# A change to a kernel

A Trainium2 kernel in raw Bass. Each change is traced through the code before it is run; then its result is given, and at the end why.

## The inputs

From the reference program:

~~~python
kernel_name = 'mk_decoder_preln_d1_seqx_r4_f5f559'
~~~

The reference program's inputs, by name, type and shape:

~~~text
x: float32 [4, 512, 512]
ctx_2048: float32 [4, 512, 512]
L0_attn_Wq: float32 [512, 2048]
L0_attn_bq: float32 [2048]
L0_attn_Wk: float32 [512, 2048]
L0_attn_bk: float32 [2048]
L0_attn_Wv: float32 [512, 2048]
L0_attn_bv: float32 [2048]
L0_attn_Wo: float32 [2048, 512]
L0_attn_bo: float32 [512]
L0_xattn_gamma: float32 []
L0_ffn_w1: float32 [1365, 512]
L0_ffn_w3: float32 [1365, 512]
L0_ffn_w2: float32 [512, 1365]
~~~

## The kernel

This version passes the check below. Parts that the changes do not touch are left out, as marked.

~~~python
from collections import namedtuple
from contextlib import ExitStack
import concourse.bass as bass
from concourse import mybir
F32 = mybir.dt.float32
F32R = mybir.dt.float32r
I32 = mybir.dt.int32
ACT = mybir.ActivationFunctionType
ALU = mybir.AluOpType
AX = mybir.AxisListType.X
P = 128
B, T, C = 4, 512, 512
CK = C // P
TJ = T // P
NH, HG = 16, 4
GROUPS = NH // HG
PB = 2
PASSES = B // PB
EPS = 1e-5
SCALE_A = float(P) ** -0.5
XH, XD = 8, 64
SCALE_X = float(XD) ** -0.5
HID = int(2 * C * 4 / 3)
HC = -(-HID // P)
# ... lines 25 to 27 left out
WS = HID * C // WP // GROUPS
assert WP * WS * GROUPS == HID * C
# ... lines 30 to 32 left out
TERNARY = 3 * HID * C // WP // WT
# ... lines 34 to 36 left out
def attention_tiles():
    for i in range(PB):
        for c in range(CK):
            yield "G", 0, i, c
    for p in range(PASSES):
        for g in range(GROUPS):
            for c in range(CK):
                for i in range(PB):
                    yield "M", p, g, c, i
                if p == PASSES - 1 and c == 1 and g:
                    yield "T", g - 1, 0
                if p == PASSES - 1 and c == 2:
                    yield "V", g
            if p == PASSES - 1 and g:
                yield "T", g - 1, 1
        for j in range(GROUPS):
            for c in range(CK):
                yield "Y", p, j, 0, c
            for c in range(CK):
                for hp in range(2):
                    yield "R", p, j, c, hp
            for c in range(CK):
                yield "Y", p, j, 1, c
            if j == GROUPS - 1 and p + 1 < PASSES:
# ... lines 61 to 66 stand in the diff
    for n, key in enumerate(attention_tiles()):
        early = key[0] == "M" and key[1] == PASSES - 1 or key[0] in "TV" or key[:4] == ("Y", PASSES - 1, 0, 0)
        allowed = range(RING_A - 1 if early else RING_A)
        pick = min(allowed, key=lambda i: -1 if held[i] is None else held[i])
        tiles.append((pick, held[pick]))
# ... lines 72 to 77 stand in the diff
Mem = namedtuple("Mem", "x1d kd vd qst kh kl vts pe_x pxh pxl x2 s t r ring")
PLACES = (0, 1, 2, 3, 4, 5, 8, 6, 7)
FIRST_STEP = (-2, 6, 15, 24)
def early_step(g, place):
    order = PLACES if g in (1, 2) else range(2 * CK)
    if place not in order:
        return None
    n = FIRST_STEP[g] + order.index(place)
    return n if n >= 0 else None
RSTD_STEPS = 1 + 12
X1_STEPS = RSTD_STEPS + 2
def early_prep(h):
    return 2 if h == 1 else 0
def newton_step(dve, link, y, tmp, v, k):
    if k == 0:
# ... lines 93 to 103 left out
def three_passes(pe, out, wh, wl, xh, xl, start, stop, shared=False):
    pe.matmul(out, wh, xh, start=start, stop=False, skip_group_check=shared)
    pe.matmul(out, wh, xl, start=False, stop=False, skip_group_check=shared)
    return pe.matmul(out, wl, xh, start=False, stop=stop, skip_group_check=shared)
def decoder_block(nc, x, ctx, wk, wq, wo, wvt, bk, bq, bv_col, bo, gamma, w1t, w3t, w2t, out):
    x1_dram = nc.dram_tensor("x1_scratch", [B, T, C], F32, kind="Internal").ap()
    stat_dram = nc.dram_tensor("stat_scratch", [B, T, 2], F32, kind="Internal").ap()
    wq_dram = [nc.dram_tensor(f"ternary_scratch{w}", list(v.shape), F32, kind="Internal").ap()
               for w, v in enumerate((w1t, w3t, w2t))]
    w_flat = [v.rearrange("a b -> (a b)").rearrange("(p n) -> p n", p=WP) for v in (w1t, w3t, w2t)]
    wq_flat = [v.rearrange("a b -> (a b)").rearrange("(p n) -> p n", p=WP) for v in wq_dram]
    stack = ExitStack()
    with stack:
        def sem(name):
            return stack.enter_context(nc.semaphore(name))
        s = {}
# ... lines 120 to 126 stand in the diff
            "st_out0", "st_out1", "st_out2", "st_out3", "x2_out", "x2_back", "row_sum", "row_q",
            "w_abs_in0", "w_abs_in1", "w_abs_in2", "w_raw0", "w_raw1", "w_raw2", "w_abs", "w_sum", "w_q", "w_pad", "w_low",
            "w_stored0", "w_stored1", "w_stored2",
            "x1d_in0", "x1d_in1", "kd_in0", "kd_in1", "vd_in", "gam_in", "w_in", "w2_in", "x2_in", "x2_kept", "r_half", "u0_ready", "u1_ready", "u0_free", "u1_free", "gh2", "gl2", "y_ready", "st_in", "xq", "qh", "ql", "kh", "kl", "vth",
            "s_ready", "s_free", "t_ready", "t_free", "r_ready", "r_free",
            "xmx", "xrinv", "xpn", "pxh", "x3n", "x3h", "link_b",
            "tanh", "gate_sp", "gate_dve", "gate_pool", "y", "y_out",
        ):
            s[name] = sem("s_" + name)
        ident = stack.enter_context(nc.sbuf_tensor("ident", [P, P], F32))
        wsum = stack.enter_context(nc.sbuf_tensor("wsum", [P, 3, GROUPS], F32))
        wmean = stack.enter_context(nc.sbuf_tensor("wmean", [P, 3], F32))
        wthr = stack.enter_context(nc.sbuf_tensor("wthr", [P, 2, 3], F32))
        wscale = stack.enter_context(nc.sbuf_tensor("wscale", [P, 1], F32))
        bst = stack.enter_context(nc.sbuf_tensor("bst", [P, PB, TJ, 6], F32))
        mvar = stack.enter_context(nc.sbuf_tensor("mvar", [P, PB, TJ, 2], F32))
# ... lines 143 to 148 left out
        bank = [stack.enter_context(nc.psum_tensor(f"bank{i}", [P, 512], F32)) for i in range(8)]
# ... lines 150 to 155 left out
        def region():
            mem, used = ExitStack(), [0]
            def put(name, at, shape, dt=F32):
                if at > used[0]:
                    mem.enter_context(nc.sbuf_tensor(name + "_gap", [P, (at - used[0]) // 4], F32))
# ... lines 161 to 163 left out
                used[0] = at + size
                return mem.enter_context(nc.sbuf_tensor(name, shape, dt))
# ... lines 166 to 169 left out
        bst_b = stack.enter_context(nc.sbuf_tensor("bst_b", [P, TJ, 6], F32))
        mv_b = stack.enter_context(nc.sbuf_tensor("mv_b", [P, TJ, 2], F32))
        rstd_b, ntmp_b, nvar_b = (stack.enter_context(nc.sbuf_tensor(n, [P, TJ], F32)) for n in ("rstd_b", "ntmp_b", "nvar_b"))
        KB = 1024
        mem, put = region()
        gh, gl = [None] * PB, [None] * PB
        for i in range(PB):
            gh[i], gl[i] = put(f"gh_{i}", 16 * i * KB, [P, CK, C], F32R), put(f"gl_{i}", (16 * i + 8) * KB, [P, CK, C], F32R)
        raw_a, raw_b = put("raw_a", 32 * KB, [P, CK, 512]), put("raw_b", 40 * KB, [P, CK, 512])
        ph, pl = put("ph", 48 * KB, [P, PB, TJ, C], F32R), put("pl", 64 * KB, [P, PB, TJ, C], F32R)
        wah, wal = put("wah", 80 * KB, [P, CK, 512], F32R), put("wal", 88 * KB, [P, CK, 512], F32R)
        wbh, wbl = put("wbh", 96 * KB, [P, CK, 512], F32R), put("wbl", 104 * KB, [P, CK, 512], F32R)
        ptf = put("ptf", 112 * KB, [P, GROUPS, 2, 512])
        pth, ptl = put("pth", 128 * KB, [P, 2, 512], F32R), put("ptl", 132 * KB, [P, 2, 512], F32R)
        yh, yl = put("yh", 136 * KB, [P, PB, CK, C], F32R), put("yl", 152 * KB, [P, PB, CK, C], F32R)
        rh, rl = put("rh", 168 * KB, [P, CK, 2, 512], F32R), put("rl", 184 * KB, [P, CK, 2, 512], F32R)
        xacc = put("xacc", 200 * KB, [P, PB, TJ, C])
# ... lines 187 to 196 left out
        xnf = [put(f"xnf{i}", (16 + 8 * i) * KB, [P, TJ, C]) for i in range(PB)]
        mem.close()
        mem, put = region()
        early = Mem(
            kd=put("e_kd", 120 * KB, [P, 2, C]), x1d=put("e_x1d", 124 * KB, [P, 2, C]), vd=put("e_vd", 128 * KB, [P, C]), qst=put("e_qst", 160 * KB, [P, 2, C], F32R),
            kh=put("e_kh", 164 * KB, [P, 2, C], F32R), kl=put("e_kl", 172 * KB, [P, 2, C], F32R),
            vts=put("e_vts", 176 * KB, [P, 4, CK, P], F32R), pe_x=put("e_pe_x", 184 * KB, [P, 4, C]),
            pxl=put("e_pxl", 192 * KB, [P, CK, C], F32R), x2=put("e_x2", 200 * KB, [P, TJ, C]),
            pxh=put("e_pxh", 208 * KB, [P, CK, C], F32R),
# ... lines 206 to 208 left out
        x2back = put("x2back", 112 * KB, [P, TJ, C])
# ... lines 210 to 212 left out
        vd, th = put("vd", 43 * KB, [P, C]), put("th", 45 * KB, [P, T])
        x2 = put("x2", 48 * KB, [P, TJ, C])
        vts = put("vts", 56 * KB, [P, 4, CK, P], F32R)
        pe_x = put("pe_x", 64 * KB, [P, 4, C])
        pxh, pxl = put("pxh", 72 * KB, [P, CK, C], F32R), put("pxl", 80 * KB, [P, CK, C], F32R)
        x2res = put("x2res", 88 * KB, [P, TJ, C])
        x1d, kd = put("x1d", 96 * KB, [P, 2, C]), put("kd", 100 * KB, [P, 2, C])
        qst, kh = put("qst", 104 * KB, [P, 2, C], F32R), put("kh", 108 * KB, [P, 2, C], F32R)
        x3h, x3l = put("x3h", 112 * KB, [P, CK, T], F32R), put("x3l", 120 * KB, [P, CK, T], F32R)
        kl = put("kl", 128 * KB, [P, 2, C], F32R)
        uu, gf = put("uu", 132 * KB, [P, T]), put("gf", 134 * KB, [P, T])
        gth, gtl = put("gth", 136 * KB, [P, HC, T], F32R), put("gtl", 158 * KB, [P, HC, T], F32R)
        w2 = put("w2", 180 * KB, [P, HC, C], F32R)
# ... lines 226 to 229 left out
        def a_bank(u):
            return bank[A_BANK[u][0]]
# ... lines 232 to 273 left out
        def t_p(b, h, q):
            if b == 0:
                return 4 * h + q
            return b * T_TILES - V_TILES + 4 * h + q + sum(values_step(v) < 4 * (h + 1) + q for v in range(0, XH, 2))
# ... lines 278 to 293 left out
        def sp_head(sp, m, b, h):
# ... lines 295 to 302 left out
            for half in range(2):
                part = slice(XD * half, XD * (half + 1))
                sp.dma_start(m.x1d[part, slot, :], rows(x1_dram, b)[XD * h:XD * (h + 1), :]).then_inc(s[f"x1d_in{slot}"], 16)
                sp.dma_start(m.kd[part, slot, :], rows(ctx, b)[XD * h:XD * (h + 1), :]).then_inc(s[f"kd_in{slot}"], 16)
        def sp_values_early(sp, h):
            if h:
                sp.wait_ge(s["a_ready"], A["V", h // 2 - 1] + 1)
            else:
                sp.wait_ge(s["a_ready"], A["R", PASSES - 2, GROUPS - 1, CK - 1, 1] + 1)
# ... lines 312 to 337 left out
        def sp_x2_kept(sp):
            sp.wait_ge(s["a_ready"], A["Y", PASSES - 1, GROUPS - 1, 1, CK - 1] + 1)
# ... lines 340 to 347 left out
        def sp_w13(sp, w):
            if w == 0:
                sp.wait_ge(s["a_ready"], A["M", PASSES - 1, GROUPS - 1, CK - 1, PB - 1] + 1)
# ... lines 351 to 356 left out
        def stage_b_sp(sp):
            p = PASSES - 1
            sp_w13(sp, 1)
            sp.wait_ge(s["a_ready"], A["R", p, GROUPS - 1, CK - 1, 1] + 1)
# ... lines 361 to 382 left out
        def pe_vt(pe, m, b, h):
# ... lines 384 to 386 left out
            for c in range(CK):
                mm = pe.transpose(tb[:, c * P:(c + 1) * P], m.vd[:, c * P:(c + 1) * P], ident[:])
            mm.then_inc(s["t_ready"], 1)
# ... lines 390 to 392 left out
        def pe_pt(pe, m, b, h, q):
# ... lines 394 to 396 left out
            for c in range(CK):
                mm = pe.transpose(tb[:, c * P:(c + 1) * P], m.pe_x[:, q, c * P:(c + 1) * P], ident[:])
            mm.then_inc(s["t_ready"], 1)
# ... lines 400 to 407 left out
        def pe_ret(pe, m, b, h, half):
# ... lines 409 to 412 left out
            cols = slice(2 * P * half, 2 * P * (half + 1))
            for c in range(CK):
                lhs = m.vts[:, h % 4, c, :]
                pe.matmul(m.r[:, cols], lhs, m.pxh[:, c, cols], start=c == 0, stop=False)
                mm = pe.matmul(m.r[:, cols], lhs, m.pxl[:, c, cols], start=False, stop=c == CK - 1)
            mm.then_inc(s["r_ready"], 1)
        def pe_up(pe, f, piece):
# ... lines 420 to 426 left out
            for cols in (slice(0, T // 2), slice(T // 2, T)) if piece == 0 else (slice(0, T),):
                if piece == 0:
                    pe.wait_ge(s["t_free"], t_x3(f, cols.stop // P))
                for c in range(CK):
                    lhs = w13[:, w, c, i * P:i * P + m]
                    pe.matmul(u_bank[w][0:m, cols], lhs, x3h[:, c, cols], start=c == 0, stop=False)
                    mm = pe.matmul(u_bank[w][0:m, cols], lhs, x3l[:, c, cols], start=False, stop=c == CK - 1)
            mm.then_inc(s[f"u{w}_ready"], 1)
        def pe_down(pe, f, t, chunks=range(HC)):
# ... lines 436 to 441 left out
            for i in chunks:
# ... lines 443 to 446 left out
                mm = pe.matmul(y_bank[t % 2][:], gtl[0:k, i, t * P:(t + 1) * P], w2[0:k, i, :], start=False, stop=i == HC - 1)
            if HC - 1 in chunks:
                mm.then_inc(s["y_ready"], 1)
        def pe_x3(pe, b, t):
# ... lines 451 to 453 left out
            for c in range(CK):
                mm = pe.transpose(tb[:, c * P:(c + 1) * P], pe_x[:, t, c * P:(c + 1) * P], ident[:])
            mm.then_inc(s["t_ready"], 1)
# ... lines 457 to 502 left out
        def act_prep(act, m, b, h):
# ... lines 504 to 507 left out
            act.activation(m.kh[:, slot, :], m.kd[:, slot, :], ACT.Copy).then_inc(s["kh"], 1)
            act.wait_ge(s["xq"], n + 1)
            act.activation(m.qst[:, slot, :], m.x1d[:, slot, :], ACT.Copy).then_inc(s["qh"], 1)
# ... lines 511 to 513 left out
        def act_vt(act, m, b, h):
            tb, high, low = v_tile(m, b, h)
            act.wait_ge(s["t_ready"], t_v(b, h) + 1)
            act.activation(high, tb, ACT.Copy).then_inc(s["vth"], 1)
        def act_px(act, m, b, h, q):
            tb = m.t[t_p(b, h, q) % 2][:].rearrange("p (c n) -> p c n", n=P)
            act.wait_ge(s["t_ready"], t_p(b, h, q) + 1)
            act.activation(m.pxh[:, :, q * P:(q + 1) * P], tb, ACT.Copy).then_inc(s["pxh"], 1)
# ... lines 522 to 533 left out
        def act_gate(act, f, piece):
            i, w = piece // 2, piece % 2
            m = chunk_rows(i)
            if w:
                act.wait_ge(s["u1_free"], 1 + f * HC + i + 1)
                act.activation(gth[0:m, i, :], gf[0:m, :], ACT.Copy).then_inc(s["gh2"], 1)
        def act_x3(act, b, t):
            tb = x3_bank(b, t)[:].rearrange("p (c n) -> p c n", n=P)
            act.wait_ge(s["t_ready"], t_x3(b, t) + 1)
            act.activation(x3h[:, :, t * P:(t + 1) * P], tb, ACT.Copy).then_inc(s["x3h"], 1)
# ... lines 544 to 576 left out
        def dve_q(dve, m, b, h):
# ... lines 578 to 581 left out
            dve.tensor_scalar(m.x1d[:, slot, :], m.x1d[:, slot, :], stx[:, h, 0:1], stx[:, h, 1:2],
                              ALU.subtract, ALU.mult).then_inc(s["xq"], 1)
        def dve_vt(dve, m, b, h):
            tb, high, low = v_tile(m, b, h)
            dve.wait_ge(s["vth"], (b - 1) * V_TILES + (h // 2 + 1))
            dve.tensor_tensor(low, tb, high.bitcast(F32), ALU.subtract).then_inc(s["t_free"], 1)
        def dve_px(dve, m, b, h, q):
            tb = m.t[t_p(b, h, q) % 2][:].rearrange("p (c n) -> p c n", n=P)
            dve.wait_ge(s["pxh"], b * S_TILES + (4 * h + q + 1))
            dve.tensor_tensor(m.pxl[:, :, q * P:(q + 1) * P], tb, m.pxh[:, :, q * P:(q + 1) * P].bitcast(F32),
                              ALU.subtract).then_inc(s["t_free"], 1)
# ... lines 593 to 598 left out
        def dve_ret(dve, m, b, h):
            n = b * XH + h
            rows_ = slice(XD * (h % 2), XD * (h % 2) + XD)
            dve.wait_ge(s["r_ready"], 2 * n + 2)
            dst = m.x2[rows_, h // 2, :]
            if h == 0:
                dve.wait_ge(s["x2_in"], b * 16 + 16)
            dve.tensor_tensor(dst, dst, m.r[0:XD, :], ALU.add).then_inc(s["r_half"], 1)
            dve.wait_ge(s["r_half"], n + 1)
            dve.tensor_tensor(dst, dst, m.r[XD:P, :], ALU.add).then_inc(s["r_free"], 1)
# ... lines 609 to 630 left out
        def dve_back(dve, link, k):
# ... lines 632 to 635 left out
            elif k < 2 * TJ - 1:
                if k == TJ:
                    for t in range(TJ):
                        ins = dve.bn_aggr(mv_b[:, t, :], bst_b[:, t, :])
                    link(ins)
# ... lines 641 to 645 left out
        def dve_x3(dve, b, count):
            def link(ins):
                count[0] += 1
                ins.then_inc(s["link_b"], 1)
# ... lines 650 to 661 left out
        def dve_x3n(dve, b, t, x2=x2):
            dve.wait_ge(s["t_ready"], t_x3(b, 0))
            dve.tensor_scalar(pe_x[:, t, :], x2[:, t, :], mv_b[:, t, 0:1], rstd_b[:, t:t + 1], ALU.subtract, ALU.mult).then_inc(s["x3n"], 1)
        def dve_x3l(dve, b, t):
            tb = x3_bank(b, t)[:].rearrange("p (c n) -> p c n", n=P)
            dve.wait_ge(s["x3h"], b * TJ + (t + 1))
            dve.tensor_tensor(x3l[:, :, t * P:(t + 1) * P], tb, x3h[:, :, t * P:(t + 1) * P].bitcast(F32),
                              ALU.subtract).then_inc(s["t_free"], 1)
# ... lines 670 to 731 left out
        def pool_prep(pool, m, b, h):
            n, slot = b * XH + h, h % 2
            pool.wait_ge(s["kh"], n + 1)
            pool.tensor_tensor(m.kl[:, slot, :], m.kd[:, slot, :], m.kh[:, slot, :].bitcast(F32), ALU.subtract).then_inc(s["kl"], 1)
            pool.wait_ge(s["qh"], n + 1)
            pool.wait_ge(s["kl"], n + 1)
            pool.tensor_tensor(m.qst[XD:P, slot, :], m.x1d[XD:P, slot, :], m.qst[XD:P, slot, :].bitcast(F32), ALU.subtract).then_inc(s["ql"], 1)
# ... lines 739 to 747 left out
        def pool_up(pool, f, piece):
            i, w = piece // 2, piece % 2
            if w:
                m = chunk_rows(i)
                pool.wait_ge(s["gh2"], f * HC + (i + 1))
                pool.tensor_tensor(gtl[0:m, i, :], gf[0:m, :], gth[0:m, i, :].bitcast(F32), ALU.subtract).then_inc(s["gl2"], 1)
# ... lines 754 to 788 left out
        def sp_slot_a(sp, p, step):
            wait_raw_a_free(sp, p, step)
            src = wk[step] if step < GROUPS else wo[step - GROUPS]
            sp.dma_start(raw_a[:], src.rearrange("(c p) n -> p c n", p=P)).then_inc(s["raw_a"], 16)
        def sp_slot_b(sp, p, step):
            if p or step:
                sp.wait_ge(s["wbl"], CK * load(p, step))
            src = wq[step].rearrange("(c p) n -> p c n", p=P) if step < GROUPS else wvt[step - GROUPS]
            sp.dma_start(raw_b[:], src).then_inc(s["raw_b"], 16)
# ... lines 798 to 827 left out
        def sp_scores(sp, p):
# ... lines 829 to 843 left out
            sp.dma_start(rowb[:, 0, :], bo.rearrange("(a n) -> a n", a=1).to_broadcast([P, C])).then_inc(s["bo_in"], 16)
# ... lines 845 to 870 left out
        def sp_scores_early(sp):
# ... lines 872 to 898 left out
            sp.dma_start(rowb[:, 0, :], bo.rearrange("(a n) -> a n", a=1).to_broadcast([P, C])).then_inc(s["bo_in"], 16)
        def sp_values(sp, p):
            if p == 0:
                sp.wait_ge(s["a_ready"], A["M", 0, GROUPS - 1, CK - 1, PB - 1] + 1)
# ... lines 903 to 933 left out
        def _(sp):
# ... lines 935 to 952 left out
        def pe_bank(pe, u):
            where, before = A_BANK[u]
            if before in T_PAIR:
                pe.wait_ge(s["att_free"], T_PAIR[before] + 1)
            elif before is not None:
                pe.wait_ge(s["a_free"], split(before))
                if where == RING_A - 1 and before < A["M", PASSES - 1, 0, 0, 0] < u:
                    pe.wait_ge(s["r_free"], XH)
        def pe_gram(pe, p, i):
            for c in range(CK):
                u = A["G", p, i, c]
                pe_bank(pe, u)
                for j in range(TJ):
                    if c == 0:
                        if p == 0:
# ... lines 968 to 982 stand in the diff
                mm = three_passes(pe, a_bank(u)[:], gh[i][:, k, c * P:(c + 1) * P], gl[i][:, k, c * P:(c + 1) * P],
                                  wah[:, k, :], wal[:, k, :], k == 0, k == CK - 1)
            if CK - 1 in ks:
                mm.then_inc(s["a_ready"], 1)
        def pe_m(pe, p, g, c):
            for i in range(PB):
                pe_m_tile(pe, p, g, c, i, range(CK))
        def pe_s(pe, p, g, c):
            pe.wait_ge(s["a_free"], split(A["M", p, g, c, PB - 1]))
            pe.wait_ge(s["wbl"], CK * load(p, g) + c + 1)
            for pr in range(2):
                n = pair(p, g, pr)
                if c == 0 and n >= 2:
                    pe.wait_ge(s["s_read"], n - 1)
                for h in range(2):
                    col = (2 * pr + h) * P
                    mm = three_passes(pe, pair_bank(pr)[:, 256 * h:256 * (h + 1)],
                                      wbh[:, c, col:col + P], wbl[:, c, col:col + P],
                                      mh[:, c % 2, :, col:col + P], ml[:, c % 2, :, col:col + P],
                                      c == 0 and h == 0, c == CK - 1 and h == 1, shared=True)
                if c == CK - 1:
                    mm.then_inc(s["s_done"], 1)
        def pe_t(pe, p, g):
            for pr in range(2):
# ... lines 1007 to 1014 left out
                for q in range(4):
                    mm = pe.transpose(late_bank(pr)[:, q * P:(q + 1) * P], pw[:, pr, q * P:(q + 1) * P], ident[:])
                mm.then_inc(s["att_ready"], 1)
        def pe_t_early(pe, g, pr):
            u = A["T", g, pr]
            pe.wait_ge(s["s_read"], pair(PASSES - 1, g, pr) + 1)
            pe_bank(pe, u)
            for q in range(4):
                mm = pe.transpose(a_bank(u)[:, q * P:(q + 1) * P], pw[:, pr, q * P:(q + 1) * P], ident[:])
            mm.then_inc(s["a_ready"], 1)
        def pe_v_early(pe, g):
            u = A["V", g]
            pe.wait_ge(s["vd_in"], 16 * (g + 1))
            pe_bank(pe, u)
            for c in range(CK):
                mm = pe.transpose(a_bank(u)[:, c * P:(c + 1) * P], early.vd[:, c * P:(c + 1) * P], ident[:])
            mm.then_inc(s["a_ready"], 1)
# ... lines 1032 to 1084 left out
        def pe_y_tile(pe, p, j, i, c, ts):
            u = A["Y", p, j, i, c]
            if 0 in ts:
                pe_bank(pe, u)
            for t in ts:
                if c == 0 and i == 0:
                    wait_a(pe, p, GROUPS + j, t)
                mm = three_passes(pe, a_bank(u)[:], ph[:, i, t, c * P:(c + 1) * P], pl[:, i, t, c * P:(c + 1) * P],
                                  wah[:, t, :], wal[:, t, :], t == 0, t == TJ - 1)
            if TJ - 1 in ts:
                mm.then_inc(s["a_ready"], 1)
# ... lines 1096 to 1098 left out
        def pe_y_early(pe):
            last = XH - 1
            for c in range(CK):
                pe_y_tile(pe, PASSES - 1, 0, 0, c, range(0, TJ // 2))
                if c == 0:
                    pe_pt(pe, early, 0, last, 0)
                if c == 1:
                    pe_pt(pe, early, 0, last, 1)
                if c == 2:
                    pe_pt(pe, early, 0, last, 3)
                if c == 3:
                    pe_ret(pe, early, 0, last, 1)
                pe_y_tile(pe, PASSES - 1, 0, 0, c, range(TJ // 2, TJ))
                if c == 0:
                    pe_ret(pe, early, 0, last - 1, 1)
                if c == 1:
                    pe_pt(pe, early, 0, last, 2)
                if c == 2:
                    pe_ret(pe, early, 0, last, 0)
        def pe_r(pe, p, j):
            pe.wait_ge(s["ptl"], GROUPS * p + j + 1)
            pe.wait_ge(s["wbl"], CK * load(p, GROUPS + j + 1))
            for c in range(CK):
                for hp in range(2):
                    u = A["R", p, j, c, hp]
                    pe_bank(pe, u)
                    for h in range(2):
                        col = slice(256 * h, 256 * (h + 1))
                        head, rows_ = 2 * hp + h, slice(c * P, (c + 1) * P)
                        mm = three_passes(pe, a_bank(u)[:, col], wbh[:, head, rows_], wbl[:, head, rows_],
                                          pth[:, hp, col], ptl[:, hp, col], True, True)
                    mm.then_inc(s["a_ready"], 1)
        def pe_out(pe, p, j, i, a):
            if a == 0:
                pe.wait_ge(s["a_free"], split(A["R", p, j, CK - 1, 1] if i == 0 else A["Y", p, j, i, CK - 1]))
# ... lines 1134 to 1139 left out
            for c in range(CK):
                mm = three_passes(pe, late_bank(n)[:], rh[:, c, a // 2, q:q + P], rl[:, c, a // 2, q:q + P],
                                  yh[:, i, c, :], yl[:, i, c, :], c == 0, c == CK - 1)
            mm.then_inc(s["out_ready"], 1)
        def pe_values(pe, p):
            for j in range(GROUPS):
                if p == PASSES - 1 and j == 0:
                    pe_y_early(pe)
                else:
                    pe_y(pe, p, j, 0)
                if j == 0:
                    pe_t(pe, p, GROUPS - 1)
                pe_r(pe, p, j)
                pe_y(pe, p, j, 1)
                last, further = j == GROUPS - 1, p + 1 < PASSES
                for i in range(PB):
                    if last and further:
# ... lines 1157 to 1162 stand in the diff
            for k in range(22):
                pe.matmul(late_bank(1)[:, 0:P], ident[:], ident[:], start=True, stop=True)
        @block.tensor
        def _(pe):
            pe.wait_ge(s["ident"], 2)
            pe_warm(pe)
            for i in range(PB):
                pe_gram(pe, 0, i)
            pe_scores(pe, 0)
            pe_values(pe, 0)
            pe_scores_early(pe)
            pe_values(pe, PASSES - 1)
            stage_b_pe(pe)
        def act_rows(act, p, i):
            if p:
                act.wait_ge(s["a_ready"], A["Y", p - 1, GROUPS - 1, i, CK - 1] + 1)
# ... lines 1179 to 1193 stand in the diff
                    act.wait_ge(s["wadd_a"], wadd_a(p, step + 1))
                act.wait_ge(s["raw_a"], 16 * (load(p, step) + 1))
                if step > GROUPS:
                    act.wait_ge(s["a_ready"], A["Y", p, step - GROUPS - 1, 1, CK - 1] + 1)
                elif step:
                    act.wait_ge(s["a_ready"], A["M", p, step - 1, CK - 1, 1] + 1)
                elif p:
                    act.wait_ge(s["a_ready"], A["Y", p - 1, GROUPS - 1, 1, CK - 1] + 1)
            for c in cs:
                act.activation(wah[:, c, :], raw_a[:, c, :], ACT.Copy).then_inc(s["wah"], 1)
        def act_bias_v(act, p, step):
            act.wait_ge(s["dv"], GROUPS * p + step - GROUPS + 1)
            for c in range(CK):
                act.activation(raw_b[:, c, :], raw_b[:, c, :], ACT.Identity, bias=dv[:, c:c + 1]).then_inc(s["vadd"], 1)
        def act_split_b(act, p, step, cs=range(CK)):
            if 0 in cs:
                if step > GROUPS:
                    act.wait_ge(s["a_ready"], A["R", p, step - GROUPS - 1, CK - 1, 1] + 1)
                elif step:
                    act.wait_ge(s["s_done"], pair(p, step - 1, 1) + 1)
                elif p:
                    act.wait_ge(s["a_ready"], A["R", p - 1, GROUPS - 1, CK - 1, 1] + 1)
            for c in cs:
# ... lines 1217 to 1220 left out
                act.activation(wbh[:, c, :], raw_b[:, c, :], ACT.Copy).then_inc(s["wbh"], 1)
        def act_t(act, p, g):
            for pr in range(2):
# ... lines 1224 to 1227 left out
                act.activation(ptf[:, g, pr, :], late_bank(pr)[:], ACT.Copy).then_inc(s["att_free"], 1)
        def act_t_early(act, g, pr):
            u = A["T", g, pr]
            act.wait_ge(s["a_ready"], u + 1)
            if g == GROUPS - 2:
                act.wait_ge(s["kl"], XH)
            act.activation(ptf[:, g, pr, :], a_bank(u)[:], ACT.Copy).then_inc(s["att_free"], 1)
        def v_tile_early(g):
            tb = a_bank(A["V", g])[:].rearrange("p (c e n) -> p e c n", e=2, n=XD)
            slots = slice(2 * g % 4, 2 * g % 4 + 2)
            return tb, early.vts[:, slots, :, 0:XD], early.vts[:, slots, :, XD:P]
        def act_v_early(act, g):
            tb, high, low = v_tile_early(g)
            act.wait_ge(s["a_ready"], A["V", g] + 1)
            act.activation(high, tb, ACT.Copy).then_inc(s["a_hi"], 1)
# ... lines 1243 to 1254 left out
        def act_scores(act, p):
            for g in range(GROUPS):
                for c in range(CK):
                    for i in range(PB):
                        act_high(act, mh[:, c % 2, i, :], A["M", p, g, c, i])
# ... lines 1260 to 1281 left out
        def act_scores_early(act):
            p = PASSES - 1
            for g in range(GROUPS):
                for place in range(2 * CK):
# ... lines 1286 to 1289 left out
                    act_high(act, mh[:, c % 2, i, :], A["M", p, g, c, i])
# ... lines 1291 to 1317 left out
        def act_y_early(act):
            p, last = PASSES - 1, XH - 1
            for c in range(CK):
                if c < 3:
                    act_px(act, early, 0, last, (0, 1, 3)[c])
                act_high(act, yh[:, 0, c, :], A["Y", p, 0, 0, c])
                if c == 0:
                    act_split_b(act, p, GROUPS)
                if c == 1:
                    act_px(act, early, 0, last, 2)
                    act_attention_half(act, p, GROUPS - 1, 1)
        def act_matrix(act, p, j):
            act.wait_ge(s["att_free"], pair(p, j, 1) + 1)
            if p and j == 0:
                act.wait_ge(s["a_ready"], A["V", GROUPS - 1] + 1)
            act.activation(pth[:], ptf[:, j], ACT.Copy).then_inc(s["pth"], 1)
        def act_values(act, p):
            for j in range(GROUPS):
                last, further = j == GROUPS - 1, p + 1 < PASSES
                if j == 0 and not further:
                    act_y_early(act)
                else:
                    for c in range(CK):
                        act_high(act, yh[:, 0, c, :], A["Y", p, j, 0, c])
                if j == 0:
                    act_t(act, p, GROUPS - 1)
                for c in range(CK):
                    for hp in range(2):
                        act_high(act, rh[:, c, hp, :], A["R", p, j, c, hp])
                if last and further:
                    act_rows(act, p + 1, 0)
                if not last:
                    act_matrix(act, p, j + 1)
                for c in range(CK):
                    act_high(act, yh[:, 1, c, :], A["Y", p, j, 1, c])
                if not last:
                    act_split_a(act, p, GROUPS + j + 1)
                    act_bias_v(act, p, GROUPS + j + 1)
                    act_split_b(act, p, GROUPS + j + 1)
                elif further:
                    act_rows(act, p + 1, 1)
# ... lines 1359 to 1365 stand in the diff
                    for t in range(TJ):
                        act_x3(act, 0, t)
        @block.scalar
        def _(act):
            act_rows(act, 0, 0)
            act_gram(act, 0, 0, range(2))
            act_rows(act, 0, 1)
            act_gram(act, 0, 0, range(2, CK))
            act_split_a(act, 0, 0)
            act_gram(act, 0, 1)
            act_split_b(act, 0, 0)
            act.wait_ge(s["w_pad"], 1)
            act_scores(act, 0)
            act_values(act, 0)
            act_scores_early(act)
# ... lines 1381 to 1383 left out
        def make_link(dve, name, chain):
            def link(ins):
                chain[0] += 1
                ins.then_inc(s[name], 1)
                dve.wait_ge(s[name], chain[0])
            return link
        def dve_moments_in(dve, link, p, i, half):
            dve.wait_ge(s[("xn_a", "xn_b")[half] + str(i)], 16 * (p + 1 if i else p))
            for j in (2 * half, 2 * half + 1):
                ins = dve.bn_stats(bst[:, i, j, :], xnf[i][:, j, :])
            link(ins)
        def dve_aggregate(dve, link, i):
            for j in range(TJ):
                ins = dve.bn_aggr(mvar[:, i, j, :], bst[:, i, j, :])
            link(ins)
# ... lines 1399 to 1403 left out
        def dve_normalise(dve, link, i, j):
            link(dve.tensor_scalar(xnf[i][:, j, :], xnf[i][:, j, :], mvar[:, i, j, 0:1], rstd[:, i, j:j + 1],
                                   ALU.subtract, ALU.mult))
            dve.tensor_scalar(xnf[i][:, j, 0:1], xnf[i][:, j, 0:1], KAPPA, None, ALU.add).then_inc(s["xn"], 1)
        def dve_pl(dve, i, j):
            dve.wait_ge(s["ph"], TJ * i + j + 1)
            dve.tensor_tensor(pl[:, i, j, :], xnf[i][:, j, :], ph[:, i, j, :].bitcast(F32), ALU.subtract).then_inc(s["pl_dve"], 1)
# ... lines 1411 to 1416 left out
        def dve_first_rows(dve, link):
            for j in range(TJ):
                dve.wait_ge(s[f"xn_t{j}"], 16)
                ins = dve.bn_stats(bst[:, 0, j, :], xnf[0][:, j, :])
            link(ins)
            dve_aggregate(dve, link, 0)
            for k in range(RSTD_STEPS):
                dve_rstd(dve, link, 0, k)
            dve_normalise_split(dve, link, 0)
        def dve_second_rows(dve, link):
            for half in range(2):
                dve_moments_in(dve, link, 0, 1, half)
            dve_aggregate(dve, link, 1)
            for k in range(RSTD_STEPS):
# ... lines 1431 to 1442 stand in the diff
            link(dve.scalar_tensor_tensor(rowb[:, 0, :], rowb[:, 0, :], 1.0 / KAPPA, rowb[:, 1, :], ALU.mult, ALU.subtract))
        def dve_row_q(dve, g):
            dve.wait_ge(s["row_q"], 32 * g)
            dve.scalar_tensor_tensor(rowq[:, 0, :], rowq[:, 0, :], 1.0 / KAPPA, rowq[:, 1, :],
                                     ALU.mult, ALU.subtract).then_inc(s["row_sum"], 1)
        def dve_add(dve, p, g, slot, c):
            raw, name = {"a": (raw_a, "wadd_a"), "b": (raw_b, "wadd_b")}[slot]
            dve.wait_ge(s[f"raw_{slot}"], 16 * (load(p, g) + 1))
            dve.tensor_tensor(raw[:, c, :], raw[:, c, :], rowb[:, 0, :], ALU.add).then_inc(s[name], 1)
        def dve_bias(dve, link, p, g, slot):
            dve_row(dve, link, p, g, slot)
            for c in range(CK):
                dve_add(dve, p, g, slot, c)
        def dve_bias_v(dve, p, j):
# ... lines 1457 to 1459 left out
            dve.scalar_tensor_tensor(dv[:], bvc[:, HG * j:HG * (j + 1)], 1.0 / KAPPA, raw_b[:, :, 0],
                                     ALU.mult, ALU.subtract).then_inc(s["dv"], 1)
        def dve_split_a(dve, p, g):
            for c in range(2):
                dve.wait_ge(s["wah"], CK * load(p, g) + c + 1)
                dve.tensor_tensor(wal[:, c, :], raw_a[:, c, :], wah[:, c, :].bitcast(F32), ALU.subtract).then_inc(s["wal_dve"], 1)
# ... lines 1466 to 1475 left out
        def dve_scores(dve, link, p):
            for g in range(GROUPS):
                for c in range(CK):
                    for i in range(PB):
                        dve_low(dve, ml[:, c % 2, i, :], mh[:, c % 2, i, :], A["M", p, g, c, i])
# ... lines 1481 to 1505 left out
        def dve_v_early(dve, g):
            tb, high, low = v_tile_early(g)
            dve.wait_ge(s["a_hi"], split(A["V", g]))
            dve.tensor_tensor(low, tb, high.bitcast(F32), ALU.subtract).then_inc(s["a_free"], 1)
# ... lines 1510 to 1515 left out
        def dve_scores_early(dve, link):
            p = PASSES - 1
            for g in range(GROUPS):
                for place in range(2 * CK):
# ... lines 1520 to 1526 left out
                    dve_low(dve, ml[:, c % 2, i, :], mh[:, c % 2, i, :], A["M", p, g, c, i])
# ... lines 1528 to 1557 left out
        def dve_y_early(dve):
            p, last = PASSES - 1, XH - 1
            for c in range(CK):
                if c < 3:
                    dve_px(dve, early, 0, last, (0, 1, 3)[c])
                if c == 3:
                    dve_ret(dve, early, 0, last)
                dve_low(dve, yl[:, 0, c, :], yh[:, 0, c, :], A["Y", p, 0, 0, c])
                if c == 1:
                    dve_px(dve, early, 0, last, 2)
                    dve_ret(dve, early, 0, last - 1)
# ... lines 1569 to 1586 left out
        def dve_next_rows(dve, link, part):
            if 0 <= part < 4:
                dve_moments_in(dve, link, 1, part // 2, part % 2)
            elif part in (4, 5):
                dve_aggregate(dve, link, part - 4)
            elif part == 7:
                for k in range(0, RSTD_STEPS // 2):
                    dve_rstd(dve, link, slice(0, PB), k)
            elif part == 8:
                for k in range(RSTD_STEPS // 2, RSTD_STEPS):
                    dve_rstd(dve, link, slice(0, PB), k)
            elif 9 <= part < 9 + PB * TJ:
                dve_normalise(dve, link, (part - 9) // TJ, (part - 9) % TJ)
        def dve_values(dve, link, p):
            for j in range(GROUPS):
                last, further = j == GROUPS - 1, p + 1 < PASSES
                if j == 0 and not further:
                    dve_y_early(dve)
                else:
                    for c in range(CK):
                        dve_low(dve, yl[:, 0, c, :], yh[:, 0, c, :], A["Y", p, j, 0, c])
                        if j and c + 1 < CK:
                            dve_between(dve, link, p, j - 1, 3 * CK + c)
                for c in range(CK):
                    for hp in range(2):
                        dve_low(dve, rl[:, c, hp, :], rh[:, c, hp, :], A["R", p, j, c, hp])
                if p == 0 and j == 0:
                    dve_weight_means(dve, link)
                if not last:
                    dve_bias_v(dve, p, j + 1)
                for c in range(CK):
                    dve_low(dve, yl[:, 1, c, :], yh[:, 1, c, :], A["Y", p, j, 1, c])
                    dve_between(dve, link, p, j, c)
                    if j and not further:
                        dve_back(dve, link, CK * (j - 1) + c)
                if last and not further:
                    dve_q(dve, main, 1, 0)
                    dve_q(dve, main, 1, 1)
                if last and further:
                    dve_bias(dve, link, p + 1, 0, "a")
                    dve_split_a(dve, p + 1, 0)
                    dve_gram(dve, p + 1, 0)
                for a in range(HG):
# ... lines 1630 to 1635 stand in the diff
                        dve_x1(dve, link, p, 0, k)
                    dve_bias(dve, link, p + 1, 0, "b")
                    dve_gram(dve, p + 1, 1)
                for a in range(HG):
# ... lines 1640 to 1645 stand in the diff
        def dve_weight_sums(dve):
            dve.wait_ge(s["w_abs"], 3 * GROUPS)
            dve.reduce_sum(wmean[:], wsum[:], axis=AX).then_inc(s["w_sum"], 1)
        def dve_weight_means(dve, link):
            dve.wait_ge(s["w_sum"], 2)
            link(dve.tensor_scalar(wmean[:], wthr[:, 0, :], 1.0 / (HID * C), None, ALU.mult))
            link(dve.tensor_scalar(wthr[:, 0, :], wmean[:], 0.5, None, ALU.mult))
            link(dve.tensor_scalar(wthr[:, 1, :], wmean[:], -0.5, None, ALU.mult))
            link(dve.tensor_tensor(wscale[:], wthr[:, 0, 0:1], wmean[:, 1:2], ALU.mult))
        def dve_ternary(dve, step):
            q, w = divmod(step, 3)
            dve.wait_ge(s[f"w_raw{w}"], 16 * (q + 1))
            if step:
                dve.wait_ge(s["w_q"], step)
            dve.tensor_scalar(wlow[:], wraw[:, w, :], wthr[0:WP, 1, w:w + 1], None, ALU.is_lt).then_inc(s["w_low"], 1)
            dve.wait_ge(s["w_low"], step + 1)
            dve.scalar_tensor_tensor(wraw[:, w, :], wraw[:, w, :], wthr[0:WP, 0, w:w + 1], wlow[:],
                                     ALU.is_gt, ALU.subtract).then_inc(s["w_q"], 1)
# ... lines 1664 to 1676 left out
        def _(dve):
# ... lines 1678 to 1691 left out
        def pool_rows(pool, p, i):
            for j in range(TJ):
                pool.wait_ge(s["ph"], TJ * (PB * p + i) + j + 1)
                pool.tensor_tensor(pl[:, i, j, :], xnf[i][:, j, :], ph[:, i, j, :].bitcast(F32), ALU.subtract).then_inc(s["pl_pool"], 1)
        def pool_split_a(pool, p, step):
            for c in range(2 if step <= GROUPS else 0, CK):
                pool.wait_ge(s["wah"], CK * load(p, step) + c + 1)
                pool.tensor_tensor(wal[:, c, :], raw_a[:, c, :], wah[:, c, :].bitcast(F32), ALU.subtract).then_inc(s["wal_pool"], 1)
        def pool_split_b(pool, p, step, cs=range(CK)):
            for c in cs:
                pool.wait_ge(s["wbh"], CK * load(p, step) + c + 1)
                pool.tensor_tensor(wbl[:, c, :], raw_b[:, c, :], wbh[:, c, :].bitcast(F32), ALU.subtract).then_inc(s["wbl"], 1)
        def pool_matrix(pool, p, j):
            pool.wait_ge(s["pth"], GROUPS * p + j + 1)
            pool.tensor_tensor(ptl[:], ptf[:, j], pth[:].bitcast(F32), ALU.subtract).then_inc(s["ptl"], 1)
# ... lines 1707 to 1748 left out
        def pool_values(pool, p):
# ... lines 1750 to 1753 left out
            for j in range(GROUPS):
                last, further = j == GROUPS - 1, p + 1 < PASSES
                if last and further:
                    pool_rows(pool, p + 1, 0)
                if not last:
# ... lines 1759 to 1761 left out
                elif further:
# ... lines 1763 to 1769 left out
        def _(pool):
            credit(pool, "pool")
            pool.memset(ident[:], 0.0).then_inc(s["ident"], 1)
            pool.wait_ge(s["ident"], 1)
            pool.affine_select(out=ident[:], in_=ident[:], compare_op=ALU.not_equal, fill=1.0, base=0,
                               pattern=[[-1, P]], channel_multiplier=1).then_inc(s["ident"], 1)
# ... lines 1776 to 1783 left out
def kernel(x, ctx_2048, L0_attn_Wq, L0_attn_bq, L0_attn_Wk, L0_attn_bk, L0_attn_Wv, L0_attn_bv, L0_attn_Wo, L0_attn_bo,
# ... lines 1785 to 1806 left out
    out = nc.dram_tensor("out_0", (B, T, C), F32, kind="ExternalOutput").ap()
# ... lines 1808 to 1810 left out
~~~

## The check

Each version is built for the chip and then run in the instruction-level simulator with its race detector on. The run must end, and the outputs must be finite and agree with the reference within bounds. A version can fail by a data race, a semaphore race, a deadlock, NaN or inf, wrong values, a read of memory that it has not written, or a refusal by the build. The simulator fills memory that was never written with NaN and refuses most reads of bytes that still belong to an earlier tile.

## Change 1, to the kernel above

~~~diff
--- before.py
+++ after.py
@@ -61,6 +61,8 @@
                 for i in range(PB):
                     for c in range(CK):
                         yield "G", p + 1, i, c
+                    for k in range(2):
+                        yield "L", p + 1, i, k
 A = {key: n for n, key in enumerate(attention_tiles())}
 def attention_banks():
     tiles, held = [], [None] * RING_A
@@ -72,6 +74,10 @@
         held[pick] = n
     return tiles
 A_BANK = attention_banks()
+UNDER = (((1, 0), (2, 0), (3, 0)), ((2, 1), (3, 1), (3, 2)))
+UNDER_PARTS = (((0, 3),), ((0, 2), (2, 3)))
+def gram_cols(p, c):
+    return slice(P * c if p else 0, C)
 T_PAIR = {u: ((PASSES - 1) * GROUPS + key[1]) * 2 + key[2] for key, u in A.items() if key[0] == "T"}
 def split(u):
     return u + 1 - sum(v <= u for v in T_PAIR)
@@ -120,7 +126,7 @@
         for name in (
             "ident", "xn_t0", "xn_t1", "xn_t2", "xn_t3",
             "xn_a0", "xn_b0", "xn_a1", "xn_b1", "raw_a", "raw_b", "row_in", "bv_in", "bo_in", "x_in", "wadd_a", "wadd_b",
-            "link", "xn", "ph", "pl_dve", "pl_pool", "a_ready", "a_hi", "a_free",
+            "link", "xn", "ph", "pl_dve", "pl_pool", "g_kept", "a_ready", "a_hi", "a_free",
             "wah", "wal_dve", "wal_pool", "wbh", "wbl",
             "s_done", "s_read", "mx", "nmx", "rinv", "dv", "vadd", "att_ready", "att_free", "pth", "ptl",
             "out_ready", "out_free", "xbo", "x1_ready", "x1_out0", "x1_out1", "x1_out2", "x1_out3",
@@ -968,15 +974,26 @@
                             pe.wait_ge(s["pl_dve"], TJ * i + j + 1)
                         else:
                             pe.wait_ge(s["pl_pool"], TJ * i + j + 1)
-                    mm = three_passes(pe, a_bank(u)[:], ph[:, i, j, c * P:(c + 1) * P], pl[:, i, j, c * P:(c + 1) * P],
-                                      ph[:, i, j, :], pl[:, i, j, :], j == 0, j == TJ - 1)
+                    cols = gram_cols(p, c)
+                    mm = three_passes(pe, a_bank(u)[:, cols], ph[:, i, j, c * P:(c + 1) * P], pl[:, i, j, c * P:(c + 1) * P],
+                                      ph[:, i, j, cols], pl[:, i, j, cols], j == 0, j == TJ - 1)
                 mm.then_inc(s["a_ready"], 1)
+        def gram_kept(i, row, col, end=None):
+            at = sum(range(CK - row, CK)) + col - row - 1
+            return ptf[:, i].rearrange("p a n -> p (a n)")[:, P * at:P * (at + (end or col + 1) - col)]
+        def pe_gram_under(pe, i, k):
+            u = A["L", PASSES - 1, i, k]
+            pe.wait_ge(s["g_kept"], i * (CK - 1) + (1 if k == 0 else CK - 1))
+            pe_bank(pe, u)
+            for n, (row, col) in enumerate(UNDER[k]):
+                mm = pe.transpose(a_bank(u)[:, n * P:(n + 1) * P], gram_kept(i, col, row), ident[:])
+            mm.then_inc(s["a_ready"], 1)
         def pe_m_tile(pe, p, g, c, i, ks):
             u = A["M", p, g, c, i]
             if 0 in ks:
                 pe_bank(pe, u)
                 if g == 0 and c == 0:
-                    pe.wait_ge(s["a_free"], split(A["G", p, i, CK - 1]))
+                    pe.wait_ge(s["a_free"], split(A["L", p, i, 1] if p else A["G", p, i, CK - 1]))
             for k in ks:
                 if c == 0 and i == 0:
                     wait_a(pe, p, g, k)
@@ -1157,6 +1174,8 @@
                         pe_gram(pe, p + 1, i)
                     for a in range(HG):
                         pe_out(pe, p, j, i, a)
+                        if last and further and a >= 1 and a - 1 < 2:
+                            pe_gram_under(pe, i, a - 1)
                         if last and not further and i:
                             pe_x3(pe, 0, a)
         def pe_warm(pe):
@@ -1179,15 +1198,31 @@
             for j in range(TJ):
                 act.wait_ge(s["xn"], TJ * (PB * p + i) + j + 1)
                 act.activation(ph[:, i, j, :], xnf[i][:, j, :], ACT.Copy).then_inc(s["ph"], 1)
-        def act_high(act, dst, u):
+        def act_high(act, dst, u, cols=slice(0, C)):
             act.wait_ge(s["a_ready"], u + 1)
-            act.activation(dst, a_bank(u)[:], ACT.Copy).then_inc(s["a_hi"], 1)
+            act.activation(dst, a_bank(u)[:, cols], ACT.Copy).then_inc(s["a_hi"], 1)
+        def under_part(dst, u, k, part):
+            lo, hi = UNDER_PARTS[k][part]
+            (row, col), rows_ = UNDER[k][lo], hi - lo
+            return (dst[:, row:row + rows_, P * col:P * (col + 1)],
+                    a_bank(u)[:, P * lo:P * hi].rearrange("p (r n) -> p r n", n=P))
+        def act_gram_under(act, i):
+            for k in range(2):
+                u = A["L", PASSES - 1, i, k]
+                act.wait_ge(s["a_ready"], u + 1)
+                for part in range(len(UNDER_PARTS[k])):
+                    dst, src = under_part(gh[i], u, k, part)
+                    ins = act.activation(dst, src, ACT.Copy)
+                ins.then_inc(s["a_hi"], 1)
         def act_gram(act, p, i, cs=range(CK)):
             if p and i == 0:
                 for w in range(3):
                     act.wait_ge(s[f"w_stored{w}"], 16 * (TERNARY // 3))
             for c in cs:
-                act_high(act, gh[i][:, c, :], A["G", p, i, c])
+                cols = gram_cols(p, c)
+                act_high(act, gh[i][:, c, cols], A["G", p, i, c], cols)
+                if p and c + 1 < CK:
+                    act.activation(gram_kept(i, c, c + 1, CK), a_bank(A["G", p, i, c])[:, P * (c + 1):], ACT.Copy).then_inc(s["g_kept"], 1)
         def act_split_a(act, p, step, cs=range(CK)):
             if 0 in cs:
                 if step < GROUPS:
@@ -1359,7 +1394,9 @@
                     act_split_a(act, p + 1, 0)
                     act_gram(act, p + 1, 0)
                     act_split_b(act, p + 1, 0)
+                    act_gram_under(act, 0)
                     act_gram(act, p + 1, 1)
+                    act_gram_under(act, 1)
                 else:
                     act_prep(act, main, 1, 0)
                     act_prep(act, main, 1, 1)
@@ -1431,12 +1468,21 @@
                 dve_rstd(dve, link, 1, k)
             dve_gram(dve, 0, 0, range(2))
             dve_normalise_split(dve, link, 1)
-        def dve_low(dve, dst, high, u):
+        def dve_low(dve, dst, high, u, cols=slice(0, C)):
             dve.wait_ge(s["a_hi"], split(u))
-            dve.tensor_tensor(dst, a_bank(u)[:], high.bitcast(F32), ALU.subtract).then_inc(s["a_free"], 1)
+            dve.tensor_tensor(dst, a_bank(u)[:, cols], high.bitcast(F32), ALU.subtract).then_inc(s["a_free"], 1)
+        def dve_gram_under(dve, i, k):
+            u = A["L", PASSES - 1, i, k]
+            dve.wait_ge(s["a_hi"], split(u))
+            for part in range(len(UNDER_PARTS[k])):
+                dst, src = under_part(gl[i], u, k, part)
+                high, _ = under_part(gh[i], u, k, part)
+                ins = dve.tensor_tensor(dst, src, high.bitcast(F32), ALU.subtract)
+            ins.then_inc(s["a_free"], 1)
         def dve_gram(dve, p, i, cs=range(CK)):
             for c in cs:
-                dve_low(dve, gl[i][:, c, :], gh[i][:, c, :], A["G", p, i, c])
+                cols = gram_cols(p, c)
+                dve_low(dve, gl[i][:, c, cols], gh[i][:, c, cols], A["G", p, i, c], cols)
         def dve_row(dve, link, p, g, slot):
             n = 2 * (GROUPS * p + g) + (slot == "b") if p < PASSES - 1 or g == 0 else 2 * GROUPS * p + 1 + g
             dve.wait_ge(s["row_in"], 32 * (n + 1))
@@ -1630,6 +1676,8 @@
                     dve_out(dve, p, j, 0, a)
                     if last:
                         dve_x1_tile(dve, link, p, 0, a)
+                    if last and further and a >= 2:
+                        dve_gram_under(dve, 0, a - 2)
                     dve_between(dve, link, p, j, CK + a)
                 if last and further:
                     for k in range(X1_STEPS):
@@ -1640,6 +1688,8 @@
                     dve_out(dve, p, j, 1, a)
                     if last:
                         dve_x1_tile(dve, link, p, 1, a)
+                    if last and further and a >= 2:
+                        dve_gram_under(dve, 1, a - 2)
                     dve_between(dve, link, p, j, 2 * CK + a)
                     if last and not further:
                         dve_x3l(dve, 0, a)
~~~

### Trace

1. The diff, hunk by hunk.
- `attention_tiles` gains keys `"L", 1, i, k` (k = 0, 1) after each i's four `"G"` keys.
- `UNDER`, `UNDER_PARTS` and `gram_cols` name block indices and column ranges.
- A semaphore `g_kept` is added.
- `pe_gram` narrows its pass 1 columns. `gram_kept` (a view of `ptf[:, i]`) and `pe_gram_under` are new. `pe_m_tile` waits for the last L instead of the last G.
- `pe_values` calls `pe_gram_under(pe, i, a - 1)` at a = 1, 2.
- ACT gets `act_high(..., cols)`, `under_part`, `act_gram_under` and a kept copy in `act_gram`. `act_values` calls `act_gram_under` for i = 0 after `act_split_b`, and for i = 1 after the second gram.
- DVE gets `dve_low(..., cols)`, `dve_gram_under` and a narrowed `dve_gram`. `dve_values` calls `dve_gram_under` at a = 2, 3 in both output loops.

2. Index check of `gram_kept`. Row 0, col 1: `sum(range(4, 4))` = 0, at = 0, and the write covers blocks 0..2. Row 1, col 2: at = 3, blocks 3..4. Row 2, col 3: 2+3 = 5, block 5. That totals 768 of the 1024 columns in `ptf[:, i]`. The read for (row, col) = (1, 0) is `gram_kept(i, 0, 1)`, block 0, which holds G[0, 1]; its transpose is G[1, 0]. For (3, 2) it is `gram_kept(i, 2, 3)`, block 5. All are in bounds and correct.

3. `under_part`. k = 0, part (0, 3): rows 1..3, column block 0, PSUM columns 0..383. k = 1, part (0, 2): rows 2..3, block 1, columns 0..255; part (2, 3): row 3, block 2, columns 256..383. Together with the upper blocks each `gh[i]` is filled. The three products hh + hl + lh are symmetric under exchange of operands, so mirroring keeps the values.

4. Does `ptf[:, 0:2]` still hold something needed? Pass 0 reads it in `act_matrix` and `pool_matrix` for j = 0 and 1. `pe_r` waits on `ptl`, and ACT later waits on `a_ready` for those R tiles before reaching the pass 1 gram. The kept bytes are at 112..115 KB and 116..119 KB, below `e_kd` at 120 KB. The next shown writer, `act_t_early`, waits on a later `a_ready` from PE, which follows the L transposes. This is ordered.

5. Is the bank still being read by ACT's kept copy when PE reuses it? `a_free` comes from DVE, which waits only for `a_hi`, incremented before the kept copy. PE however waits `g_kept` at 1 for L0 and at 3 for L1 (4 and 6 for i = 1). With a ring of four or more banks, each G bank is taken over only after such a wait. The value of `RING_A` is in a left-out line, so this stays a small doubt. The kept copy and `dve_low` may also read one bank at once. The Trainium skill's PSUM page says two reading engines on one bank and quadrant do collide on the chip; whether the simulator reports read against read is not shown.

6. Is a `g_kept` wait met? ACT increments it three times inside `act_gram(act, 1, 0)`. That call waits for `a_ready` of the G tiles, and PE issues those in `pe_gram(pe, 1, 0)` before `pe_out` and L. So PE's L0 and L1 for i = 0 can be issued, provided their banks are free. Those depend on earlier tiles whose `a_free` DVE gives in `dve_gram(dve, p + 1, 0)` or before, ahead of its output loop.

7. DVE order at p = 0, j = 3, from the printed lines: `dve_bias(p + 1, 0, "a")`, `dve_split_a`, `dve_gram(dve, 1, 0)`. The loop over a follows: a = 0, 1 do `dve_out` and `dve_x1_tile`; a = 2 does those and then `dve_gram_under(dve, 0, 0)`; a = 3 does k = 1. Only after the loop come `dve_x1`, `dve_bias(dve, link, p + 1, 0, "b")` and `dve_gram(dve, p + 1, 1)`.

8. ACT order at the same place: `act_split_a(act, 1, 0)`, `act_gram(act, 1, 0)`, `act_split_b(act, 1, 0)`, `act_gram_under(act, 0)`, `act_gram(act, 1, 1)`, `act_gram_under(act, 1)`. Question: does `act_split_b` need anything DVE issues after `dve_gram_under`?

9. For step 0, `act_split_b` copies `raw_b[:, c, :]` into `wbh`. `dve_add` with slot "b" rewrites `raw_b[:, c, :]` in place with the bias row and increments `wadd_b`. Four lines at the head of the ACT loop are left out. Those bytes are DVE's to write before ACT reads them, and the version before the change passes a race detector, so a `wadd_b` wait stands on ACT's path; the printed `split_a` twin is `act.wait_ge(s["wadd_a"], ...)`. Pass 0 gives 4 × 4 = 16 increments of `wadd_b`, so pass 1, step 0, c = 0 needs the 17th. The only printed source of that increment is `dve_bias(..., p + 1, 0, "b")`, after the a loop.

10. What does DVE wait for at a = 2? `dve.wait_ge(s["a_hi"], split(u))` with u = `A["L", 1, 0, 0]`. No T key precedes it, so the threshold is u + 1. ACT has incremented `a_hi` once for each of the u earlier tiles, the last in `act_gram(act, 1, 0)`. The missing increment is `ins.then_inc(s["a_hi"], 1)` in `act_gram_under(act, 0)`, which sits behind `act_split_b` on ACT's queue.

11. Can another increment fill the gap? `a_hi` is incremented by `act_high`, `act_gram_under` and `act_v_early`, all on ACT, which is stopped. PE's L transpose gives only `a_ready`. The Trainium skill's PSUM page states that ScalarE and VectorE queues are strict FIFO, so neither engine passes its wait. DVE holds at u + 1 and ACT holds for the 17th `wadd_b`: a closed cycle on every schedule.

12. Before the change, DVE went through the a loop without a gram wait and reached the "b" bias, which released ACT. For i = 1, `dve_gram_under(dve, 1, ...)` comes after the bias and would have been fine.

13. Weighing: indices, values and `ptf` ownership hold; the shared bank reads are only a possible complaint. The crossed order of `dve_gram_under(dve, 0, 0)` and the "b" bias against `act_split_b` and `act_gram_under(act, 0)` is certain, so the forecast is a deadlock near the end of pass 0.

Verdict before the run: it deadlocks (chance of passing: 5 in 100).

### Result

The version failed with a data race.

~~~text
PsumBankConflict: PSUM bank conflict (core 0): DVE READ(bank0) and the earlier Activation READ(bank0) both use PSUM bank 0, partitions 0-31, and nothing orders them: the earlier instruction is Activation instruction #262 and engine DVE is only synchronized with Activation instructions through #261.
Prior Instruction I-8254 : ACT Activation out=[dt.float32@ptf_set:[[4096, 128], [1, 384]]] in=[dt.float32@bank0_set+128:[[512, 128], [1, 384]], 0, 1, 0] func=ActivationFunctionType.Copy  update:S[s_g_kept]++1
Current Instruction I-10409 : DVE TensorTensor wait:S[s_a_hi]>=105 out=[dt.float32r@gl_0_set:[[2048, 128], [1, 512]]] in=[dt.float32@bank0_set:[[512, 128], [1, 512]], dt.float32@gh_0_set:[[2048, 128], [1, 512]]] op=AluOpType.subtract  update:S[s_a_free]++1
Prior Instruction Traceback:
  File 
~~~

## Trying a fix

Step 5 found it: at `s_a_hi` 105, tile `A["G", 1, 0, 0]`, DVE reads bank0 beside Activation #262, the 384-column kept copy. That copy must precede the `a_hi` increment. Steps 7 to 11's likely deadlock needs `act_gram_under(act, 0)` before `act_split_b`.

~~~diff
--- before.py
+++ after.py
@@ -1221,7 +1221,8 @@
             for c in cs:
                 cols = gram_cols(p, c)
+                if p and c + 1 < CK:
+                    act.wait_ge(s["a_ready"], A["G", p, i, c] + 1)
+                    act.activation(gram_kept(i, c, c + 1, CK), a_bank(A["G", p, i, c])[:, P * (c + 1):], ACT.Copy).then_inc(s["g_kept"], 1)
                 act_high(act, gh[i][:, c, cols], A["G", p, i, c], cols)
-                if p and c + 1 < CK:
-                    act.activation(gram_kept(i, c, c + 1, CK), a_bank(A["G", p, i, c])[:, P * (c + 1):], ACT.Copy).then_inc(s["g_kept"], 1)
         def act_split_a(act, p, step, cs=range(CK)):
             if 0 in cs:
@@ -1394,6 +1395,6 @@
                     act_split_a(act, p + 1, 0)
                     act_gram(act, p + 1, 0)
+                    act_gram_under(act, 0)
                     act_split_b(act, p + 1, 0)
-                    act_gram_under(act, 0)
                     act_gram(act, p + 1, 1)
                     act_gram_under(act, 1)
~~~

The `a_hi` increment now follows both ACT reads, so DVE's read and PE's reuse through `a_free` are ordered behind them. The first L tiles need the kept copies, which stand earlier on ACT's own queue, and PE outputs and DVE frees that the old version produced before the "b" bias, so the swap should close no new cycle. All counts stay. Left-out users of `ptf`'s bytes and left-out waits in the second output loop remain the risk, a modest one. Chance of passing: 84 in 100.

The patched version passed the check.

The run confirms that both hunks together pass, though the patched version was not run on a chip. The first hunk cures the conflict, and the change's work is all kept. ACT's high copy of tiles c = 0 to 2 now follows the kept copy, and `act_split_b` starts after both L tiles of i = 0. The second hunk answers a deadlock that rests on a left-out wait, and no run tested it alone.

## Why change 1 failed

The rule is the checker's, in its message: accesses of two engines to one bank and the same partitions need an order, reads against reads included. An `a_hi` wait covers ACT's queue only up to the instruction that makes the counted increment. Before the change `act_high` was ACT's only read of a G tile, so that wait covered it.

A chip would be exposed too. The Trainium skill's PSUM page measured ScalarE-read with VectorE-read on one bank and quadrant raising `PSUM_COLLISION`, status 1004, with mostly wrong data for colliding readers. This kernel on a chip: not run.

The trace in hindsight. Step 5 found the pair, "The kept copy and `dve_low` may also read one bank at once", and cited the page that calls it a collision, then left it because the simulator's treatment of two reads was "not shown". Step 13 ranked it as "only a possible complaint", though no schedule gives the two reads an order. DVE reaches that `dve_low` before `dve_gram_under(dve, 0, 0)`, so the conflict is met before the forecast deadlock.

Step 5's claim that a G bank is taken over only after a `g_kept` wait holds under its own condition of four or more banks; `RING_A` is in a left-out line. That wait orders PE's writes, not DVE's read.

The deadlock of steps 7 to 11 was never reached by a run. It is likely real, but its `wadd_b` wait is in left-out lines, and the pass of the patched version, which has no such cycle, does not prove it.

To carry over. When a second read of a PSUM bank is added on one engine, check that the wait which lets another engine use the bank covers the last of the reads, by an increment made at that read or ordered after it; a read against a read counts as a conflict.
